# GRU tail of the last group: second chunk split into two half-width parts on separate PSUM bank sets, with a rearranged output blend

A Trainium2 kernel in raw Bass, reviewed for correctness before it was run.

## The reference

~~~python
import numpy as np
import jax
import jax.numpy as jnp
def _softmax(x, axis=-1):
    return jax.nn.softmax(x, axis=axis)
def _gelu(x):
    return jax.nn.gelu(x, approximate=True)
def _silu(x):
    return jax.nn.silu(x)
def _sigmoid(x):
    return jax.nn.sigmoid(x)
def _layernorm(x, axis=-1, eps=1e-05):
    m = jnp.mean(x, axis=axis, keepdims=True)
    v = jnp.var(x, axis=axis, keepdims=True)
    return (x - m) / jnp.sqrt(v + eps)
def _scatter_add(tgt, idx, src, axis=0):
    return tgt.at[idx].add(src)
def _segment_sum(src, seg, n):
    return jax.ops.segment_sum(src, seg, n)
kernel_name = 'mk_adj_preln_d1_adj_r2_369c6d'
def setup_inputs(seed: int=0):
    np.random.seed(seed)
    _w = jnp.asarray
    def _rec_inputs():
        import jax
        import jax.numpy as jnp
        _gk = jax.random.key(seed)
        x = 7.22e-05 + 1 * jax.random.normal(jax.random.fold_in(_gk, 1), (64, 128, 128), jnp.float32)
        _w = (1.0 + jnp.arange(128, dtype=jnp.float32)) ** (-0.5)
        _w = _w / _w.mean()
        _pij = jnp.clip(0.125 * _w[:, None] * _w[None, :], 0.0, 1.0)
        _a = jax.random.uniform(jax.random.fold_in(_gk, 2), (64, 128, 128)) < _pij
        _a = jnp.logical_or(_a, jnp.swapaxes(_a, -1, -2))
        _a = jnp.logical_or(_a, jnp.eye(128, dtype=bool))
        _af = _a.astype(jnp.float32)
        adj = _af
        return (x, adj)
    x, adj = _rec_inputs()
    def _L0_gnn_setup():
        import jax, jax.numpy as jnp
        import numpy as np
        from jax import lax
        DIM = 128
        EPS = 1e-05
        def _bn(h, g, b, m, v):
            scale = g / jnp.sqrt(v + EPS)
            return h * scale[None, :, None] + (b - m * scale)[None, :, None]
        def _conv1d(h, w, pad):
            return lax.conv_general_dilated(h, w, window_strides=(1,), padding=[(pad, pad)], dimension_numbers=('NCH', 'OIH', 'NCH'))
        key = jax.random.key(seed)
        ks = jax.random.split(key, 16)
        bs, n, d = (16, 1024, DIM)
        s = 0.05
        return {'x': jax.random.normal(ks[0], (bs, n, d), jnp.float32), 'mask': jnp.ones((bs, n, n), jnp.float32), 'w_se': jax.random.normal(ks[1], (3, d), jnp.float32) * s, 'b_se': jnp.zeros((3,), jnp.float32), 'conv1_w': jax.random.normal(ks[2], (d, d, 1), jnp.float32) * s, 'bn1_g': jnp.ones((d,), jnp.float32), 'bn1_b': jnp.zeros((d,), jnp.float32), 'bn1_m': jnp.zeros((d,), jnp.float32), 'bn1_v': jnp.ones((d,), jnp.float32), 'conv2_w': jax.random.normal(ks[3], (d, d, 17), jnp.float32) * s, 'bn2_g': jnp.ones((d,), jnp.float32), 'bn2_b': jnp.zeros((d,), jnp.float32), 'bn2_m': jnp.zeros((d,), jnp.float32), 'bn2_v': jnp.ones((d,), jnp.float32), 'w_msg': jax.random.normal(ks[4], (d, d), jnp.float32) * s, 'b_msg': jnp.zeros((d,), jnp.float32), 'w_ih': jax.random.normal(ks[5], (3 * d, 2 * d), jnp.float32) * s, 'b_ih': jnp.zeros((3 * d,), jnp.float32), 'w_hh': jax.random.normal(ks[6], (3 * d, d), jnp.float32) * s, 'b_hh': jnp.zeros((3 * d,), jnp.float32)}
    _L0_gnn_all = _L0_gnn_setup()
    _L0_gnn_in = {k: v for k, v in _L0_gnn_all.items() if k in ('w_se', 'b_se', 'conv1_w', 'bn1_g', 'bn1_b', 'bn1_m', 'bn1_v', 'conv2_w', 'bn2_g', 'bn2_b', 'bn2_m', 'bn2_v', 'w_msg', 'b_msg', 'w_ih', 'b_ih', 'w_hh', 'b_hh')}
    del _L0_gnn_all
    return {'x': x, 'adj': adj, 'L0_gnn_w_se': _L0_gnn_in['w_se'], 'L0_gnn_b_se': _L0_gnn_in['b_se'], 'L0_gnn_conv1_w': _L0_gnn_in['conv1_w'], 'L0_gnn_bn1_g': _L0_gnn_in['bn1_g'], 'L0_gnn_bn1_b': _L0_gnn_in['bn1_b'], 'L0_gnn_bn1_m': _L0_gnn_in['bn1_m'], 'L0_gnn_bn1_v': _L0_gnn_in['bn1_v'], 'L0_gnn_conv2_w': _L0_gnn_in['conv2_w'], 'L0_gnn_bn2_g': _L0_gnn_in['bn2_g'], 'L0_gnn_bn2_b': _L0_gnn_in['bn2_b'], 'L0_gnn_bn2_m': _L0_gnn_in['bn2_m'], 'L0_gnn_bn2_v': _L0_gnn_in['bn2_v'], 'L0_gnn_w_msg': _L0_gnn_in['w_msg'], 'L0_gnn_b_msg': _L0_gnn_in['b_msg'], 'L0_gnn_w_ih': _L0_gnn_in['w_ih'], 'L0_gnn_b_ih': _L0_gnn_in['b_ih'], 'L0_gnn_w_hh': _L0_gnn_in['w_hh'], 'L0_gnn_b_hh': _L0_gnn_in['b_hh']}
def reference(x, adj, L0_gnn_w_se, L0_gnn_b_se, L0_gnn_conv1_w, L0_gnn_bn1_g, L0_gnn_bn1_b, L0_gnn_bn1_m, L0_gnn_bn1_v, L0_gnn_conv2_w, L0_gnn_bn2_g, L0_gnn_bn2_b, L0_gnn_bn2_m, L0_gnn_bn2_v, L0_gnn_w_msg, L0_gnn_b_msg, L0_gnn_w_ih, L0_gnn_b_ih, L0_gnn_w_hh, L0_gnn_b_hh):
    import jax
    import jax.numpy as jnp
    def _L0_gnn_ref(x, mask, w_se, b_se, conv1_w, bn1_g, bn1_b, bn1_m, bn1_v, conv2_w, bn2_g, bn2_b, bn2_m, bn2_v, w_msg, b_msg, w_ih, b_ih, w_hh, b_hh):
        import jax, jax.numpy as jnp
        import numpy as np
        from jax import lax
        DIM = 128
        EPS = 1e-05
        def _bn(h, g, b, m, v):
            scale = g / jnp.sqrt(v + EPS)
            return h * scale[None, :, None] + (b - m * scale)[None, :, None]
        def _conv1d(h, w, pad):
            return lax.conv_general_dilated(h, w, window_strides=(1,), padding=[(pad, pad)], dimension_numbers=('NCH', 'OIH', 'NCH'))
        d = x.shape[-1]
        xc = jnp.transpose(x, (0, 2, 1))
        h = _bn(_conv1d(xc, conv1_w, 0), bn1_g, bn1_b, bn1_m, bn1_v)
        h = jax.nn.relu(h)
        h = _bn(_conv1d(h, conv2_w, 8), bn2_g, bn2_b, bn2_m, bn2_v)
        x_conv = jnp.transpose(jax.nn.relu(h + xc), (0, 2, 1))
        s = x @ w_se.T + b_se
        sq = jnp.sum(s * s, axis=-1)
        dist = sq[:, :, None] + sq[:, None, :] - 2.0 * jnp.einsum('bnd,bmd->bnm', s, s)
        A = jnp.exp(-dist) * mask
        msg = jax.nn.relu(x @ w_msg.T + b_msg)
        x_nmp = jnp.einsum('bnm,bmd->bnd', A, msg)
        x_in = jnp.concatenate([x_conv, x_nmp], axis=-1)
        gi = x_in @ w_ih.T + b_ih
        gh = x @ w_hh.T + b_hh
        gi_r, gi_z, gi_n = (gi[..., :d], gi[..., d:2 * d], gi[..., 2 * d:])
        gh_r, gh_z, gh_n = (gh[..., :d], gh[..., d:2 * d], gh[..., 2 * d:])
        r = jax.nn.sigmoid(gi_r + gh_r)
        z = jax.nn.sigmoid(gi_z + gh_z)
        nn_ = jnp.tanh(gi_n + r * gh_n)
        return (1.0 - z) * nn_ + z * x
    h = jnp.maximum(_layernorm(x, axis=-1), 0.0)
    x = x + _L0_gnn_ref(h, adj, L0_gnn_w_se, L0_gnn_b_se, L0_gnn_conv1_w, L0_gnn_bn1_g, L0_gnn_bn1_b, L0_gnn_bn1_m, L0_gnn_bn1_v, L0_gnn_conv2_w, L0_gnn_bn2_g, L0_gnn_bn2_b, L0_gnn_bn2_m, L0_gnn_bn2_v, L0_gnn_w_msg, L0_gnn_b_msg, L0_gnn_w_ih, L0_gnn_b_ih, L0_gnn_w_hh, L0_gnn_b_hh)
    return x
_drawn_inputs = setup_inputs
def setup_inputs(seed=0):
    import zlib
    import numpy as np
    out = dict(_drawn_inputs(seed))
    spreads = {'L0_gnn_b_se': (0.0, 0.8),
     'L0_gnn_bn1_g': (1.0, 0.6),
     'L0_gnn_bn1_b': (0.0, 0.481),
     'L0_gnn_bn1_m': (0.0, 0.454),
     'L0_gnn_bn1_v': (1.0, 0.6),
     'L0_gnn_bn2_g': (1.0, 0.6),
     'L0_gnn_bn2_b': (0.0, 0.748),
     'L0_gnn_bn2_m': (0.0, 0.692),
     'L0_gnn_bn2_v': (1.0, 0.6),
     'L0_gnn_b_msg': (0.0, 0.1),
     'L0_gnn_b_ih': (0.0, 0.28),
     'L0_gnn_b_hh': (0.0, 0.384)}
    factors = {}
    for name, (base, spread) in spreads.items():
        noise = np.random.default_rng([zlib.crc32(name.encode()), seed]).standard_normal(out[name].shape)
        drawn = base * np.exp(spread * noise) if base else spread * noise
        out[name] = jnp.asarray(drawn.astype(out[name].dtype))
    for name, factor in factors.items():
        out[name] = (out[name] * factor).astype(out[name].dtype)
    return out
~~~

## The kernel before

This version passed the check below.

Parts that the change does not touch are left out, as marked.

~~~python
from contextlib import ExitStack
import concourse.bass as bass
from concourse import mybir
F32 = mybir.dt.float32
F32R = mybir.dt.float32r
ALU = mybir.AluOpType
ACT = mybir.ActivationFunctionType
P = 128
NB = 64
GB = 8
NG = NB // GB
GW = GB * P
NCH = 2
CW = GW // NCH
TAPS = 17
EPS = 1e-5
HALF, QUART = P // 2, P // 4
CPAD = P + 8
UPAD = CPAD // 2
VPAD = QUART + 4
VN = QUART + 1
QW = QUART * GB
W16 = 0
BB, BA, BC, AB, AA, AC, CB, CA, CC = (1 + 4 * i for i in range(9))
NT = 37
CONV1 = NT
R, Z, N = 0, 1, 2
def IH(gate, part):
    return NT + 1 + 2 * gate + part
def HH(gate):
    return NT + 7 + gate
NBLK = NT + 10
SUBS = [
    [BB, BB + 1, BB + 2, BB + 3, W16], [BA, BA + 1, BA + 2, BA + 3, W16], [BC, BC + 1, BC + 2, BC + 3],
    [AB, AB + 1, AB + 2, AB + 3, W16], [AA, AA + 1, AA + 2, AA + 3, W16], [AC, AC + 1, AC + 2, AC + 3],
    [CB, CB + 1, CB + 2, CB + 3], [CA, CA + 1, CA + 2, CA + 3], [CC, CC + 1, CC + 2, CC + 3],
]
MW = P + 4
SLOT = 32
KD = 16
(G1, G2, B1, B2, M1, M2, V1, V2, BIR, BIZ, BIN, BHR, BHZ, BHN,
 SC1, SC2, C1B, C2B, HR, HZ, HN) = range(21)
NPAR = 14
def gnn_kernel(nc, x_nm, x_t, adj_t, w_in, w_conv, w_gate, par_in, row_in, out):
    ctx = ExitStack()
    with ctx:
        def sb(name, shape, dt=F32):
            return ctx.enter_context(nc.sbuf_tensor(name, shape, dt))
        def sem(name):
            return ctx.enter_context(nc.semaphore(name))
        ident = sb("ident", [P, P])
        par = sb("par", [P, 24])
        neg_half = sb("neg_half", [P, GB])
        row_raw = sb("row_raw", [33, 3 * MW])
        row_hi = sb("row_hi", [33, 3 * MW], F32R)
        row = sb("row", [P, 3 * MW], F32R)
        ones = sb("ones", [P, P], F32R)
        wt_hi = sb("wt_hi", [P, NBLK, P], F32R)
        wt_lo = sb("wt_lo", [P, NBLK, P], F32R)
        w_a = sb("w_a", [P, P + MW])
# ... lines 61 to 103 left out
        ps = ctx.enter_context(nc.psum_tensor("ps", [P, 8, CW], F32))
        x_landed, xh_landed, wa_landed, w2_landed, wg_landed, par_landed, row_landed, xt_landed, mask_landed = (
            sem("x_landed"), sem("xh_landed"), sem("wa_landed"), sem("w2_landed"), sem("wg_landed"),
            sem("par_landed"), sem("row_landed"), sem("xt_landed"), sem("mask_landed"))
        out_stored = [sem(f"out_stored{c}") for c in range(NCH)]
        pool_set, ident_ready, pool_par, par_ready, row_ready, pads_set = (
            sem("pool_set"), sem("ident_ready"), sem("pool_par"), sem("par_ready"), sem("row_ready"),
            sem("pads_set"))
        row_split, sums_ready, wt_hi_ready, wt_lo_ready = (
            sem("row_split"), sem("sums_ready"), sem("wt_hi_ready"), sem("wt_lo_ready"))
        stats_ready, mv_ready, pool_ln, rstd_ready, hn_ready = (
            sem("stats_ready"), sem("mv_ready"), sem("pool_ln"), sem("rstd_ready"), sem("hn_ready"))
        ht_ps, hf_ready, hg_ready, h_lo_ready = (
            sem("ht_ps"), sem("hf_ready"), sem("hg_ready"), sem("h_lo_ready"))
        conv1_ps, c_ready, u_ready, vtb_ready, vtu_ready = (
            sem("conv1_ps"), sem("c_ready"), sem("u_ready"), sem("vtb_ready"), sem("vtu_ready"))
        v_hib_ready, v_hiu_ready, v_lob_ready, v_lou_ready = (
            sem("v_hib_ready"), sem("v_hiu_ready"), sem("v_lob_ready"), sem("v_lou_ready"))
        conv2_ps, mbs_ready, mb_ready, y_ready, xc_hi_ready, xc_lo_ready = (
            sem("conv2_ps"), sem("mbs_ready"), sem("mb_ready"), sem("y_ready"), sem("xc_hi_ready"),
            sem("xc_lo_ready"))
        msg_ps, s_ready, msg_ready, pool_s, slots_ready, rows_ps, rows_ready = (
            sem("msg_ps"), sem("s_ready"), sem("msg_ready"), sem("pool_s"), sem("slots_ready"), sem("rows_ps"),
            sem("rows_ready"))
        dist_ps, e_ready, a_ready, nmp_ps, n_hi_ready, n_lo_ready = (
            sem("dist_ps"), sem("e_ready"), sem("a_ready"), sem("nmp_ps"), sem("n_hi_ready"), sem("n_lo_ready"))
        ghn_ps, r_ps, gin_ps, z_ps, ghn_ready, r_ready, z_ready = (
            sem("ghn_ps"), sem("r_ps"), sem("gin_ps"), sem("z_ps"), sem("ghn_ready"), sem("r_ready"),
            sem("z_ready"))
        rg_ready, v_ready, cand_ready, diff_ready, sum_ready, zd_ready, out_ready = (
            sem("rg_ready"), sem("v_ready"), sem("cand_ready"), sem("diff_ready"), sem("sum_ready"),
            sem("zd_ready"), sem("out_ready"))
        def every(first, count, step=2):
            return slice(first, first + step * (count - 1) + 1, step)
        def bank(i):
            return ps[:, i, :]
        def cols(c):
            return slice(c * CW, (c + 1) * CW)
        def quarter(i):
            return ps[:, i, 0:QW].rearrange("p (l b) -> p l b", b=GB)
        def stored(k, n=1):
            return wt_hi[:, k:k + n, :], wt_lo[:, k:k + n, :]
        raw16 = w2[:, 0:16, :].rearrange("p (k r) c -> p r k c", r=4)
        fbk = fb.rearrange("p (k r) c -> p r k c", r=2)
        fabk = fab.rearrange("p k r c -> p r k c")
        LOTS = [
            (w_a[:, 0:P].unsqueeze(1), CONV1, 1),
            (w2[:, 16:17, :], W16, 1),
            (fbb, BB, 4),
            (fbk[:, 0], BA, 4),
            (fbk[:, 1], BC, 4),
            (fabk[:, 0], AB, 4),
            (raw16[:, 0], AA, 4),
            (raw16[:, 2], AC, 4),
            (fabk[:, 1], CB, 4),
            (raw16[:, 1], CA, 4),
            (raw16[:, 3], CC, 4),
            (wg[:, 6:9, :], HH(0), 3),
            (wg[:, 0:6, :], IH(0, 0), 6),
        ]
        LOT_OF_SUB = [3, 4, 5, 6, 7, 8, 9, 10, 11]
        LOT_OF_GATES = len(LOTS)
        block = ctx.enter_context(nc.Block())
        @block.sync
        def _(sp):
            sp.dma_start(xin[:, 0:4, :], x_nm[0, :, 0:4, :]).then_inc(xh_landed, 16)
            sp.dma_start(xin[:, 4:8, :], x_nm[0, :, 4:8, :]).then_inc(x_landed, 16)
            sp.dma_start(w_a[:], w_in).then_inc(wa_landed, 16)
            sp.dma_start(w2[:], w_conv).then_inc(w2_landed, 16)
            sp.dma_start(wg, w_gate).then_inc(wg_landed, 16)
            sp.dma_start(mask[:], adj_t[0]).then_inc(mask_landed, 16)
            for g in range(NG):
                if g + 1 < NG:
                    sp.wait_ge(hn_ready, NCH * (g + 1))
                    sp.dma_start(xin[:], x_nm[g + 1]).then_inc(x_landed, 16)
                upto(sp, sum_ready, NCH * g)
                sp.dma_start(xt[:], x_t[g]).then_inc(xt_landed, 16)
                if g > 0:
                    for c in range(NCH):
                        sp.wait_ge(out_ready, NCH * (g - 1) + c + 1)
                        sp.dma_start(out[g - 1, :, cols(c)], ob[c]).then_inc(out_stored[c], 16)
                if g + 1 < NG:
                    sp.wait_ge(a_ready, NCH * (g + 1))
                    sp.dma_start(mask[:], adj_t[g + 1]).then_inc(mask_landed, 16)
            for c in range(NCH):
                sp.wait_ge(out_ready, NCH * (NG - 1) + c + 1)
                sp.dma_start(out[NG - 1, :, cols(c)], ob[c]).then_inc(out_stored[c], 16)
            for c in range(NCH):
                sp.wait_ge(out_stored[c], 16 * NG)
        @block.gpsimd
        def _(pool):
            pool.memset(ident[:], 0.0).then_inc(pool_set, 1)
            pool.memset(neg_half[:], -0.5).then_inc(pool_set, 1)
            pool.wait_ge(pool_set, 2)
            pool.affine_select(out=ident[:], in_=ident[:], compare_op=ALU.not_equal, fill=1.0, base=0,
                               pattern=[[-1, P]], channel_multiplier=1).then_inc(ident_ready, 1)
            pool.memset(row[:].bitcast(F32), 0.0).then_inc(row_ready, 1)
            pool.memset(ones[:].bitcast(F32), 0.0).then_inc(row_ready, 1)
            pool.wait_ge(row_ready, 2)
            pool.memset(ones[0:1, :].bitcast(F32), 1.0).then_inc(row_ready, 1)
            pool.memset(ones[32:33, :].bitcast(F32), 1.0).then_inc(row_ready, 1)
            pool.wait_ge(row_ready, 4)
            pool.memset(slots[:].bitcast(F32), 0.0).then_inc(pool_set, 1)
            pool.wait_ge(pool_set, 3)
            pool.memset(slots[:, 0, :, 14:16].bitcast(F32), 1.0).then_inc(pool_set, 1)
            pool.memset(slots[:, 1, :, 12:14].bitcast(F32), 1.0).then_inc(pool_set, 1)
            def ln_scale(g):
                pool.wait_ge(mv_ready, g + 1)
                upto(pool, hn_ready, NCH * g)
                pool.tensor_scalar(vpe[:], mv[:, :, 1], EPS, None, ALU.add).then_inc(pool_ln, 1)
                pool.tensor_scalar(nmean[:], mv[:, :, 0], -1.0, None, ALU.mult).then_inc(pool_ln, 1)
                pool.wait_ge(pool_ln, 3 * g + 2)
                pool.tensor_tensor(rstd[:], vpe[:], neg_half[:], ALU.pow).then_inc(pool_ln, 1)
                pool.wait_ge(pool_ln, 3 * g + 3)
                pool.tensor_tensor(nmr[:], nmean[:], rstd[:], ALU.mult).then_inc(rstd_ready, 1)
            def two(i):
                return par[:, i:i + 2]
            def affine():
                pool.wait_ge(par_landed, 16)
                pool.tensor_scalar(two(V1), two(V1), EPS, None, ALU.add).then_inc(pool_par, 1)
                pool.wait_ge(pool_par, 1)
                pool.tensor_tensor(two(SC1), two(V1), neg_half[:, 0:2], ALU.pow).then_inc(pool_par, 1)
                pool.wait_ge(pool_par, 2)
                pool.tensor_tensor(two(SC1), two(SC1), two(G1), ALU.mult).then_inc(pool_par, 1)
                pool.wait_ge(pool_par, 3)
                pool.tensor_tensor(two(C1B), two(M1), two(SC1), ALU.mult).then_inc(pool_par, 1)
                pool.wait_ge(pool_par, 4)
                pool.tensor_tensor(two(C1B), two(B1), two(C1B), ALU.subtract).then_inc(pool_par, 1)
                pool.tensor_tensor(two(HR), two(BIR), two(BHR), ALU.add).then_inc(pool_par, 1)
                pool.wait_ge(pool_par, 6)
                pool.tensor_scalar(two(HR), two(HR), 0.5, None, ALU.mult).then_inc(pool_par, 1)
                pool.tensor_scalar(par[:, HN:HN + 1], par[:, BHN:BHN + 1], 0.5, None,
                                   ALU.mult).then_inc(pool_par, 1)
            def distances(g):
                pool.wait_ge(s_ready, 2 * g + 2)
                upto(pool, rows_ps, g)
                left, right = slots[:, 0], slots[:, 1]
                def twice(a):
                    return a.unsqueeze(2).broadcast_to([P, GB, 2, 3])
                def six(a, first):
                    return a[:, :, first:first + 6].rearrange("p b (r k) -> p b r k", k=3)
                s = s_sb[:, :, 0:3]
                base = 10 * g
                pool.tensor_copy(six(left, 0), twice(s)).then_inc(pool_s, 1)
                pool.tensor_tensor(ssq[:], s, s, ALU.mult).then_inc(pool_s, 1)
                pool.wait_ge(pool_s, base + 2)
                pool.tensor_tensor(sq[:], ssq[:, :, 0], ssq[:, :, 1], ALU.add).then_inc(pool_s, 1)
                pool.tensor_tensor(six(left, 6), twice(s), six(left, 0), ALU.subtract).then_inc(pool_s, 1)
                pool.wait_ge(pool_s, base + 4)
                pool.tensor_tensor(sq[:], sq[:], ssq[:, :, 2], ALU.add).then_inc(pool_s, 1)
                halves = right[:, :, 0:12].rearrange("p b (r h k) -> p b r h k", r=2, h=2)
                hi = left[:, :, 0:6].rearrange("p b (r k) -> p b r k", k=3)
                lo = left[:, :, 6:12].rearrange("p b (r k) -> p b r k", k=3)
                pool.wait_ge(pool_s, base + 5)
                pool.tensor_scalar(sq[:], sq[:], -0.5, None, ALU.mult).then_inc(pool_s, 1)
                pool.tensor_copy(halves[:, :, :, 0, :], hi.bitcast(F32)).then_inc(pool_s, 1)
                pool.wait_ge(pool_s, base + 7)
# ... lines 261 to 266 left out
            def by_graphs(g, c):
                pool.wait_ge(hf_ready, NCH * g + c + 1)
                upto(pool, msg_ps, g)
                pool.tensor_copy(hg[:, :, c * HALF:(c + 1) * HALF],
                                 hf[g % 2][:, cols(c)].rearrange("p (n b) -> p b n", b=GB)).then_inc(hg_ready, 1)
            pool.wait_ge(pool_set, 5)
            ln_scale(0)
# ... lines 274 to 284 left out
        def _(act):
            act.dma_start(par[:, 0:NPAR], par_in).then_inc(par_landed, 16)
            act.dma_start(row_raw[0:1, :], row_in).then_inc(row_landed, 16)
            act.dma_start(row_raw[32:33, :], row_in).then_inc(row_landed, 16)
            def lot_high(n):
# ... lines 290 to 298 left out
                elif n == 11:
                    act.wait_ge(wg_landed, 16)
                act.activation(wt_hi[:, first:first + count, :], source, ACT.Copy).then_inc(wt_hi_ready, 1)
            def ln_rows(g):
                act.wait_ge(rstd_ready, g + 1)
# ... lines 304 to 309 left out
            def h_rows(g, c, src):
# ... lines 311 to 313 left out
                act.activation(h_hi[g % 2][:, cols(c)], bank(src), ACT.Relu)
                act.activation(hf[g % 2][:, cols(c)], bank(src), ACT.Relu).then_inc(hf_ready, 1)
            def conv1_rows(g, c, src):
                act.wait_ge(conv1_ps, NCH * g + c + 1)
# ... lines 318 to 320 left out
                act.activation(cp[:, 4 + c * HALF:4 + (c + 1) * HALF, :],
                               bank(src).rearrange("p (n b) -> p n b", b=GB), ACT.Relu,
                               bias=par[:, C1B:C1B + 1], scale=par[:, SC1:SC1 + 1]).then_inc(c_ready, 1)
            def v_high_b(g):
                act.wait_ge(c_ready, NCH * g + NCH)
# ... lines 326 to 337 left out
            def m_shared(g, i):
# ... lines 339 to 344 left out
                act.activation(mbs[i][:], ps[:, 0, 0:QW], ACT.Identity, scale=par[:, SC2:SC2 + 1],
                               **bias).then_inc(mbs_ready, 1)
            def messages(g):
                act.wait_ge(msg_ps, g + 1)
# ... lines 349 to 361 left out
            def exponent(g):
                act.wait_ge(dist_ps, g + 1)
                upto(act, nmp_ps, NCH * g)
                act.activation(aff[:].rearrange("p (q i) n -> p i q n", i=4),
                               ps[:, 3:7, 0:2 * P].rearrange("p i (q n) -> p i q n", n=P), ACT.Exp,
                               scale=2.0).then_inc(e_ready, 1)
            def n_high(g, c, src):
                act.wait_ge(nmp_ps, NCH * g + c + 1)
                upto(act, z_ps, NCH * g)
                act.activation(n_hi[:, :, 4 * c:4 * c + 4], bank(src).rearrange("p (b n) -> p n b", n=P),
                               ACT.Copy).then_inc(n_hi_ready, 1)
            def xc_high(g):
                act.wait_ge(y_ready, 7 * g + 7)
                for c in range(NCH):
                    act.activation(xc_hi[:, cols(c)], y[:, cols(c)], ACT.Relu).then_inc(xc_hi_ready, 1)
            def ghn_rows(g, c):
                act.wait_ge(ghn_ps, NCH * g + c + 1)
                upto(act, out_ready, NCH * (g - 1) + c + 1)
                act.activation(gn[c][:], bank(3), ACT.Identity, bias=par[:, HN:HN + 1],
                               scale=0.5).then_inc(ghn_ready, 1)
            def reset_rows(g, c):
                act.wait_ge(r_ps, NCH * g + c + 1)
                upto(act, rg_ready, NCH * (g - 1) + c + 1)
                act.activation(gr[c], bank(4), ACT.Tanh, bias=par[:, HR:HR + 1], scale=0.5).then_inc(r_ready, 1)
            def update_rows(g, c):
                act.wait_ge(z_ps, NCH * g + c + 1)
                upto(act, zd_ready, NCH * (g - 1) + c + 1)
                act.activation(gz[c], bank(6), ACT.Tanh, bias=par[:, HZ:HZ + 1], scale=0.5).then_inc(z_ready, 1)
            def candidate(g, c):
                act.wait_ge(v_ready, NCH * g + c + 1)
                act.activation(gn[c][:], gn[c][:], ACT.Tanh, bias=par[:, BIN:BIN + 1]).then_inc(cand_ready, 1)
            lot_high(0)
            ln_rows(0)
            h_rows(0, 0, 6)
            h_rows(0, 1, 3)
            act.wait_ge(row_landed, 32)
            act.wait_ge(row_ready, 2)
            act.activation(row[0:1, :], row_raw[0:1, :], ACT.Copy).then_inc(row_split, 1)
            act.activation(row_hi[32:33, :], row_raw[32:33, :], ACT.Copy).then_inc(row_split, 1)
            lot_high(1)
            lot_high(2)
            act.wait_ge(pool_par, 5)
            act.wait_ge(pads_set, 2)
            conv1_rows(0, 0, 0)
            conv1_rows(0, 1, 7)
            act.wait_ge(pads_set, 6)
            lot_high(3)
# ... lines 409 to 416 left out
            for g in range(NG):
                ahead = g + 1 < NG
                if g > 0:
                    update_rows(g - 1, 1)
                    candidate(g - 1, 1)
                factor_rows(g)
                m_shared(g, 0)
                exponent(g)
                if ahead:
                    ln_rows(g + 1)
                m_shared(g, 1)
                n_high(g, 0, 5)
                if ahead:
                    h_rows(g + 1, 0, 6)
                m_shared(g, 2)
                n_high(g, 1, 7)
                if ahead:
                    h_rows(g + 1, 1, 3)
                if g == 0:
                    act.wait_ge(pool_par, 8)
                ghn_rows(g, 0)
                xc_high(g)
                if ahead:
                    conv1_rows(g + 1, 0, 0)
                    conv1_rows(g + 1, 1, 7)
                    v_high_b(g + 1)
                reset_rows(g, 0)
                update_rows(g, 0)
                ghn_rows(g, 1)
                candidate(g, 0)
                if ahead:
                    messages(g + 1)
                    v_high_u(g + 1)
                reset_rows(g, 1)
            update_rows(NG - 1, 1)
            candidate(NG - 1, 1)
        @block.vector
        def _(dve):
            def stats_of(g, j):
                return dve.bn_stats(stats[:, j, :], xin[:, j, :])
            def moments(g):
                dve.wait_ge(stats_ready, g + 1)
                upto(dve, rstd_ready, g)
                for j in range(GB):
                    last = dve.bn_aggr(mv[:, j, :], stats[:, j, :])
                last.then_inc(mv_ready, 1)
            def ln_stats(g):
                dve.wait_ge(x_landed, 16 * (g + 1))
                for j in range(GB):
                    last = stats_of(g, j)
                last.then_inc(stats_ready, 1)
                moments(g)
            def lot_low(n):
                source, first, count = LOTS[n]
                dve.wait_ge(wt_hi_ready, n + 1)
                dve.tensor_tensor(wt_lo[:, first:first + count, :], source, wt_hi[:, first:first + count, :],
                                  ALU.subtract).then_inc(wt_lo_ready, 1)
            def h_low(g, c):
                dve.wait_ge(hf_ready, NCH * g + c + 1)
                upto(dve, z_ps, NCH * (g - 2) + c + 1)
                dve.tensor_tensor(h_lo[g % 2][:, cols(c)], hf[g % 2][:, cols(c)], h_hi[g % 2][:, cols(c)],
                                  ALU.subtract).then_inc(h_lo_ready, 1)
# ... lines 479 to 514 left out
            def join_b(g, t):
                if t == 0:
                    dve.wait_ge(mbs_ready, 3 * g + 1)
                    upto(dve, y_ready, 7 * (g - 1) + 1)
                dve.wait_ge(conv2_ps, 9 * g + 2 + t)
                dve.scalar_tensor_tensor(out=mb[:, :, t, :], in0=quarter(1 + t), scalar=par[:, SC2:SC2 + 1],
                                         in1=mbs[0][:].rearrange("p (l b) -> p l b", b=GB), op0=ALU.mult,
                                         op1=ALU.add).then_inc(mb_ready, 1)
            def add_h(g):
                dve.wait_ge(mb_ready, 2 * g + 2)
                upto(dve, xc_lo_ready, NCH * g)
                upto(dve, xc_hi_ready, NCH * g)
                dve.tensor_tensor(y[:].rearrange("p (j s b) -> p j s b", s=2, b=GB),
                                  hf[g % 2][:].rearrange("p (j s b) -> p j s b", s=2, b=GB),
                                  mb[:].rearrange("p l t b -> p (l t) b").unsqueeze(2).broadcast_to(
                                      [P, HALF, 2, GB]), ALU.add).then_inc(y_ready, 1)
            def y_at(s):
                return y[:].rearrange("p (l t s b) -> p l t s b", t=2, s=2, b=GB)[:, :, :, s, :]
            def add_shared(g, s):
                dve.wait_ge(mbs_ready, 3 * g + 2 + s)
                dve.wait_ge(y_ready, 7 * g + 1)
                dve.tensor_tensor(y_at(s), y_at(s),
                                  mbs[1 + s][:].rearrange("p (l b) -> p l b", b=GB).unsqueeze(2).broadcast_to(
                                      [P, QUART, 2, GB]), ALU.add).then_inc(y_ready, 1)
            def join_y(g, s, t):
                dve.wait_ge(conv2_ps, 9 * g + 3 * (1 + s) + 2 + t)
                dve.wait_ge(y_ready, 7 * g + 2 + 3 * s)
                at = y_at(s)[:, :, t, :]
                dve.scalar_tensor_tensor(out=at, in0=quarter(1 + t), scalar=par[:, SC2:SC2 + 1], in1=at,
                                         op0=ALU.mult, op1=ALU.add).then_inc(y_ready, 1)
            def xc_low(g, c):
                dve.wait_ge(xc_hi_ready, NCH * g + c + 1)
                upto(dve, z_ps, NCH * (g - 1) + c + 1)
                dve.scalar_tensor_tensor(out=xc_lo[:, cols(c)], in0=y[:, cols(c)], scalar=0.0, in1=xc_hi[:, cols(c)],
                                         op0=ALU.max, op1=ALU.subtract).then_inc(xc_lo_ready, 1)
            def masked(g, c):
                dve.wait_ge(e_ready, g + 1)
                dve.wait_ge(mask_landed, 16 * (g + 1))
                bs = slice(4 * c, 4 * c + 4)
                dve.tensor_tensor(aff[:, bs, :], aff[:, bs, :], mask[:, bs, :], ALU.mult).then_inc(a_ready, 1)
            def n_low(g, c, src):
                dve.wait_ge(n_hi_ready, NCH * g + c + 1)
                upto(dve, z_ps, NCH * g)
                bs = slice(4 * c, 4 * c + 4)
                dve.tensor_tensor(n_lo[:, :, bs], bank(src).rearrange("p (b n) -> p n b", n=P), n_hi[:, :, bs],
                                  ALU.subtract).then_inc(n_lo_ready, 1)
            def reset(g, c):
                dve.wait_ge(r_ready, NCH * g + c + 1)
                dve.wait_ge(ghn_ready, NCH * g + c + 1)
                dve.scalar_tensor_tensor(out=gn[c][:], in0=gr[c], scalar=1.0, in1=gn[c][:], op0=ALU.add,
                                         op1=ALU.mult).then_inc(rg_ready, 1)
                dve.wait_ge(rg_ready, NCH * g + c + 1)
                dve.wait_ge(gin_ps, NCH * g + c + 1)
                dve.tensor_tensor(gn[c][:], bank(5), gn[c][:], ALU.add).then_inc(v_ready, 1)
            def update(g, c):
                dve.wait_ge(cand_ready, NCH * g + c + 1)
                dve.tensor_tensor(gd[c], hf[g % 2][:, cols(c)], gn[c][:], ALU.subtract).then_inc(diff_ready, 1)
                dve.wait_ge(xt_landed, 16 * (g + 1))
                dve.tensor_tensor(gn[c][:], gn[c][:], xt[:, cols(c)], ALU.add).then_inc(sum_ready, 1)
                dve.wait_ge(z_ready, NCH * g + c + 1)
                dve.wait_ge(diff_ready, NCH * g + c + 1)
                dve.scalar_tensor_tensor(out=gd[c], in0=gz[c], scalar=1.0, in1=gd[c], op0=ALU.add,
                                         op1=ALU.mult).then_inc(zd_ready, 1)
                dve.wait_ge(zd_ready, NCH * g + c + 1)
                dve.wait_ge(sum_ready, NCH * g + c + 1)
                upto(dve, out_stored[c], 16 * g)
                dve.scalar_tensor_tensor(out=ob[c], in0=gd[c], scalar=0.5, in1=gn[c][:], op0=ALU.mult,
                                         op1=ALU.add).then_inc(out_ready, 1)
            dve.memset(cp[:, 0:4, :], 0.0).then_inc(pads_set, 1)
            dve.memset(cp[:, 4 + P:CPAD, :], 0.0).then_inc(pads_set, 1)
            for v in (v_hi, v_lo):
                dve.memset(v[:, :, 0:1, :].bitcast(F32), 0.0).then_inc(pads_set, 1)
                dve.memset(v[:, :, 1 + VN:VPAD, :].bitcast(F32), 0.0).then_inc(pads_set, 1)
            dve.wait_ge(xh_landed, 16)
            for j in range(4):
                stats_of(0, j)
            dve.wait_ge(x_landed, 16)
            for j in range(4, GB):
                last = stats_of(0, j)
            last.then_inc(stats_ready, 1)
            moments(0)
            lot_low(0)
            dve.wait_ge(w2_landed, 16)
            dve.tensor_tensor(fb, w2[:, 0:16:2, :], w2[:, 1:16:2, :], ALU.add).then_inc(sums_ready, 1)
            dve.wait_ge(sums_ready, 1)
            dve.tensor_tensor(fbb, fb[:, 0:8:2, :], fb[:, 1:8:2, :], ALU.add).then_inc(sums_ready, 1)
            h_low(0, 0)
            h_low(0, 1)
# ... lines 603 to 612 left out
            raw = w2[:, 0:16, :].rearrange("p (k r) c -> p k r c", r=4)
            dve.tensor_tensor(fab, raw[:, :, 0:2, :], raw[:, :, 2:4, :], ALU.add).then_inc(sums_ready, 1)
            level1(0)
            lot_low(5)
# ... lines 617 to 621 left out
            for g in range(NG):
# ... lines 623 to 638 left out
                n_low(g, 0, 5)
                if ahead:
                    h_low(g + 1, 0)
                add_shared(g, 1)
                n_low(g, 1, 7)
                join_y(g, 1, 0)
                if ahead:
                    h_low(g + 1, 1)
                join_y(g, 1, 1)
                xc_low(g, 0)
                xc_low(g, 1)
                if ahead:
                    level2_b(g + 1)
                    level1(g + 1)
                    v_low_b(g + 1)
                reset(g, 0)
                if ahead:
                    level2_u(g + 1)
                update(g, 0)
                if ahead:
                    v_low_u(g + 1)
                reset(g, 1)
            update(NG - 1, 1)
        @block.tensor
        def _(pe):
            def three(dst, blk, hi, lo, start, stop):
                pe.matmul(dst, wt_hi[:, blk, :], hi, start=start, stop=False)
                pe.matmul(dst, wt_hi[:, blk, :], lo, start=False, stop=False)
                return pe.matmul(dst, wt_lo[:, blk, :], hi, start=False, stop=stop)
            def h_transpose(g, c, dst):
                pe.wait_ge(hn_ready, NCH * g + c + 1)
                upto(pe, e_ready, g)
                for j in range(4):
                    last = pe.transpose(ps[:, dst, j * P:(j + 1) * P], hn[:, 4 * c + j, :], ident[:])
                last.then_inc(ht_ps, 1)
            def conv1(g, c, dst):
                pe.wait_ge(h_lo_ready, NCH * g + c + 1)
                if c == 0:
                    upto(pe, mbs_ready, 3 * g)
                else:
                    upto(pe, n_lo_ready, NCH * g)
                three(bank(dst), CONV1, h_hi[g % 2][:, cols(c)], h_lo[g % 2][:, cols(c)], True,
                      True).then_inc(conv1_ps, 1)
            def messages(g):
                pe.wait_ge(c_ready, NCH * g + 1)
                pe.wait_ge(hg_ready, NCH * g + NCH)
                upto(pe, y_ready, 7 * g)
                counts = (3, 3, 2)
                for k, count in enumerate(counts):
# ... lines 688 to 719 left out
            def sub_conv(g, q):
# ... lines 721 to 728 left out
                else:
                    if v == 0:
                        pe.wait_ge(v_lou_ready, 3 * g + (3 if i == 2 else 1))
                        pe.wait_ge(mbs_ready, 3 * g + i)
                    elif i == 1:
                        if v == 1:
                            pe.wait_ge(v_lou_ready, 3 * g + 2)
                        pe.wait_ge(mb_ready, 2 * g + v)
                    else:
                        pe.wait_ge(y_ready, 7 * g + 2 + v)
                dst = quarter(v)
                taps = SUBS[q]
# ... lines 741 to 743 left out
                last.then_inc(conv2_ps, 1)
            def gates_h(g, c, ahead):
                h = (h_hi[g % 2][:, cols(c)], h_lo[g % 2][:, cols(c)])
                if c == 0:
# ... lines 748 to 751 left out
                    if g == 0:
                        pe.wait_ge(wt_lo_ready, LOT_OF_GATES)
                else:
                    pe.wait_ge(ghn_ready, NCH * g + 1)
                three(bank(3), HH(N), *h, True, True).then_inc(ghn_ps, 1)
                if c:
                    pe.wait_ge(r_ready, NCH * g + 1)
                three(bank(4), HH(R), *h, True, False)
                if c:
                    pe.wait_ge(z_ready, NCH * g + 1)
                three(bank(6), HH(Z), *h, True, False)
            def gates_in(g, c):
                nm = [n[:, c * HALF:(c + 1) * HALF, :] for n in (n_hi, n_lo)]
                xc = (xc_hi[:, cols(c)], xc_lo[:, cols(c)])
                if c == 0:
                    pe.wait_ge(n_lo_ready, NCH * g + NCH)
                three(bank(4), IH(R, 1), *nm, False, False)
                if c:
                    pe.wait_ge(v_ready, NCH * g + 1)
                three(bank(5), IH(N, 1), *nm, True, False)
                three(bank(6), IH(Z, 1), *nm, False, False)
                pe.wait_ge(xc_lo_ready, NCH * g + c + 1)
                three(bank(4), IH(R, 0), *xc, False, True).then_inc(r_ps, 1)
                three(bank(5), IH(N, 0), *xc, False, True).then_inc(gin_ps, 1)
                three(bank(6), IH(Z, 0), *xc, False, True).then_inc(z_ps, 1)
            pe.wait_ge(ident_ready, 1)
            h_transpose(0, 0, 6)
            h_transpose(0, 1, 3)
            pe.wait_ge(wt_lo_ready, 1)
            conv1(0, 0, 0)
            conv1(0, 1, 7)
            pe.wait_ge(row_split, 3)
            pe.wait_ge(row_ready, 4)
            messages(0)
            for g in range(NG):
                ahead = g + 1 < NG
                sub_conv(g, 0)
                factor_transposes(g)
                sub_conv(g, 1)
                distance(g)
                sub_conv(g, 2)
                sub_conv(g, 3)
                sub_conv(g, 4)
                sub_conv(g, 5)
                gather(g, 0, 5)
                if ahead:
                    h_transpose(g + 1, 0, 6)
                sub_conv(g, 6)
                gather(g, 1, 7)
                if ahead:
                    h_transpose(g + 1, 1, 3)
                sub_conv(g, 7)
                sub_conv(g, 8)
                gates_h(g, 0, ahead)
                if ahead:
                    conv1(g + 1, 0, 0)
                    conv1(g + 1, 1, 7)
                gates_in(g, 0)
                gates_h(g, 1, ahead)
                if ahead:
                    messages(g + 1)
                gates_in(g, 1)
def upto(engine, semaphore, count):
    if count > 0:
        engine.wait_ge(semaphore, count)
def kernel(**inputs):
    import numpy as np
    import concourse.bacc as bacc
    from concourse.bass_utils import run_bass_kernel_spmd
    def given(name):
        return np.asarray(inputs["L0_gnn_" + name])
    x = np.asarray(inputs["x"]).reshape(NG, GB, P, P)
    adj = np.asarray(inputs["adj"]).reshape(NG, GB, P, P)
    arrays = {}
    arrays["x_nm"] = x.reshape(NG, GB, GB, 16, P).transpose(0, 3, 1, 2, 4).reshape(NG, P, GB, P)
    arrays["x_t"] = x.transpose(0, 3, 2, 1).reshape(NG, P, GW)
    arrays["adj_t"] = adj.transpose(0, 3, 1, 2)
    none = np.zeros((P, 1), x.dtype)
    arrays["w_in"] = np.concatenate(
        [given("conv1_w")[:, :, 0].T, given("w_msg").T, given("w_se").T, none], axis=1)
# ... lines 832 to 842 left out
    args = [nc.dram_tensor(k, v.shape, mybir.dt.from_np(v.dtype), kind="ExternalInput").ap()
            for k, v in arrays.items()]
    out = nc.dram_tensor("out", (NG, P, GW), F32, kind="ExternalOutput").ap()
# ... lines 846 to 849 left out
~~~

## The change

The last chunk of the last group has no following work to hide behind, so its gate matmuls, activations, blend and store run as one long serial chain. The change cuts that chunk into two parts of 256 columns, each with its own four PSUM banks, so that the engines overlap one part with the other and the first store leaves earlier. The blend is rewritten as `x + z*h + (1-z)*n`. The `z*h + x` half is done before the candidate arrives, and ScalarE computes `1-z` into the idle `hf[0]`.

~~~diff
--- before.py
+++ after.py
@@ -38,9 +38,9 @@
 MW = P + 4
 SLOT = 32
 KD = 16
 (G1, G2, B1, B2, M1, M2, V1, V2, BIR, BIZ, BIN, BHR, BHZ, BHN,
- SC1, SC2, C1B, C2B, HR, HZ, HN) = range(21)
+ SC1, SC2, C1B, C2B, HR, HZ, HN, HALVES) = range(22)
 NPAR = 14
 def gnn_kernel(nc, x_nm, x_t, adj_t, w_in, w_conv, w_gate, par_in, row_in, out):
     ctx = ExitStack()
     with ctx:
@@ -126,8 +126,9 @@
             sem("msg_ps"), sem("s_ready"), sem("msg_ready"), sem("pool_s"), sem("slots_ready"), sem("rows_ps"),
             sem("rows_ready"))
         dist_ps, e_ready, a_ready, nmp_ps, n_hi_ready, n_lo_ready = (
             sem("dist_ps"), sem("e_ready"), sem("a_ready"), sem("nmp_ps"), sem("n_hi_ready"), sem("n_lo_ready"))
+        half_set, keep_ready, kept_ready = sem("half_set"), sem("keep_ready"), sem("kept_ready")
         ghn_ps, r_ps, gin_ps, z_ps, ghn_ready, r_ready, z_ready = (
             sem("ghn_ps"), sem("r_ps"), sem("gin_ps"), sem("z_ps"), sem("ghn_ready"), sem("r_ready"),
             sem("z_ready"))
         rg_ready, v_ready, cand_ready, diff_ready, sum_ready, zd_ready, out_ready = (
@@ -138,8 +139,17 @@
         def bank(i):
             return ps[:, i, :]
         def cols(c):
             return slice(c * CW, (c + 1) * CW)
+        LAST = NCH * NG - 1
+        PART_BANKS = {1: (3, 4, 5, 6), 2: (0, 1, 2, 7)}
+        PW = CW // 2
+        def part_cols(p):
+            return slice(CW + (p - 1) * PW, CW + p * PW)
+        def local(p):
+            return slice((p - 1) * PW, p * PW)
+        def part_bank(i):
+            return ps[:, i, 0:PW]
         def quarter(i):
             return ps[:, i, 0:QW].rearrange("p (l b) -> p l b", b=GB)
         def stored(k, n=1):
             return wt_hi[:, k:k + n, :], wt_lo[:, k:k + n, :]
@@ -184,17 +194,20 @@
                         sp.dma_start(out[g - 1, :, cols(c)], ob[c]).then_inc(out_stored[c], 16)
                 if g + 1 < NG:
                     sp.wait_ge(a_ready, NCH * (g + 1))
                     sp.dma_start(mask[:], adj_t[g + 1]).then_inc(mask_landed, 16)
-            for c in range(NCH):
-                sp.wait_ge(out_ready, NCH * (NG - 1) + c + 1)
-                sp.dma_start(out[NG - 1, :, cols(c)], ob[c]).then_inc(out_stored[c], 16)
-            for c in range(NCH):
-                sp.wait_ge(out_stored[c], 16 * NG)
+            sp.wait_ge(out_ready, LAST)
+            sp.dma_start(out[NG - 1, :, cols(0)], ob[0]).then_inc(out_stored[0], 16)
+            for p in (1, 2):
+                sp.wait_ge(out_ready, LAST + p)
+                sp.dma_start(out[NG - 1, :, part_cols(p)], ob[1][:, local(p)]).then_inc(out_stored[1], 16)
+            sp.wait_ge(out_stored[0], 16 * NG)
+            sp.wait_ge(out_stored[1], 16 * (NG + 1))
         @block.gpsimd
         def _(pool):
             pool.memset(ident[:], 0.0).then_inc(pool_set, 1)
             pool.memset(neg_half[:], -0.5).then_inc(pool_set, 1)
+            pool.memset(par[:, HALVES:HALVES + 1], 0.5).then_inc(half_set, 1)
             pool.wait_ge(pool_set, 2)
             pool.affine_select(out=ident[:], in_=ident[:], compare_op=ALU.not_equal, fill=1.0, base=0,
                                pattern=[[-1, P]], channel_multiplier=1).then_inc(ident_ready, 1)
             pool.memset(row[:].bitcast(F32), 0.0).then_inc(row_ready, 1)
@@ -386,8 +399,27 @@
             def update_rows(g, c):
                 act.wait_ge(z_ps, NCH * g + c + 1)
                 upto(act, zd_ready, NCH * (g - 1) + c + 1)
                 act.activation(gz[c], bank(6), ACT.Tanh, bias=par[:, HZ:HZ + 1], scale=0.5).then_inc(z_ready, 1)
+            def part_ghn(p):
+                act.wait_ge(ghn_ps, LAST + p)
+                act.wait_ge(out_ready, NCH * (NG - 1))
+                act.activation(gn[1][:, local(p)], part_bank(PART_BANKS[p][0]), ACT.Identity,
+                               bias=par[:, HN:HN + 1], scale=0.5).then_inc(ghn_ready, 1)
+            def part_gates(p):
+                _, r_bank, _, z_bank = PART_BANKS[p]
+                act.wait_ge(r_ps, LAST + p)
+                act.activation(gr[1][:, local(p)], part_bank(r_bank), ACT.Tanh, bias=par[:, HR:HR + 1],
+                               scale=0.5).then_inc(r_ready, 1)
+                act.wait_ge(z_ps, LAST + p)
+                act.activation(gz[1][:, local(p)], part_bank(z_bank), ACT.Tanh, bias=par[:, HZ:HZ + 1],
+                               scale=0.5).then_inc(z_ready, 1)
+                act.wait_ge(z_ready, LAST + p)
+                act.activation(hf[0][:, local(p)], gz[1][:, local(p)], ACT.Identity, bias=par[:, HALVES:HALVES + 1],
+                               scale=-0.5).then_inc(keep_ready, 1)
+                act.wait_ge(v_ready, LAST + p)
+                act.activation(gn[1][:, local(p)], gn[1][:, local(p)], ACT.Tanh,
+                               bias=par[:, BIN:BIN + 1]).then_inc(cand_ready, 1)
             def candidate(g, c):
                 act.wait_ge(v_ready, NCH * g + c + 1)
                 act.activation(gn[c][:], gn[c][:], ACT.Tanh, bias=par[:, BIN:BIN + 1]).then_inc(cand_ready, 1)
             lot_high(0)
@@ -441,16 +473,22 @@
                     conv1_rows(g + 1, 1, 7)
                     v_high_b(g + 1)
                 reset_rows(g, 0)
                 update_rows(g, 0)
-                ghn_rows(g, 1)
+                if ahead:
+                    ghn_rows(g, 1)
+                else:
+                    part_ghn(1)
+                    part_ghn(2)
                 candidate(g, 0)
                 if ahead:
                     messages(g + 1)
                     v_high_u(g + 1)
-                reset_rows(g, 1)
-            update_rows(NG - 1, 1)
-            candidate(NG - 1, 1)
+                if ahead:
+                    reset_rows(g, 1)
+            act.wait_ge(half_set, 1)
+            for p in (1, 2):
+                part_gates(p)
         @block.vector
         def _(dve):
             def stats_of(g, j):
                 return dve.bn_stats(stats[:, j, :], xin[:, j, :])
@@ -579,8 +617,32 @@
                 dve.wait_ge(sum_ready, NCH * g + c + 1)
                 upto(dve, out_stored[c], 16 * g)
                 dve.scalar_tensor_tensor(out=ob[c], in0=gd[c], scalar=0.5, in1=gn[c][:], op0=ALU.mult,
                                          op1=ALU.add).then_inc(out_ready, 1)
+            def part_update(p):
+                here, gin_bank = local(p), PART_BANKS[p][2]
+                n, held = gn[1][:, here], gd[1][:, here]
+                dve.wait_ge(r_ready, LAST + p)
+                dve.wait_ge(ghn_ready, LAST + p)
+                dve.scalar_tensor_tensor(out=n, in0=gr[1][:, here], scalar=1.0, in1=n, op0=ALU.add,
+                                         op1=ALU.mult).then_inc(rg_ready, 1)
+                dve.wait_ge(rg_ready, LAST + p)
+                dve.wait_ge(gin_ps, LAST + p)
+                dve.tensor_tensor(n, part_bank(gin_bank), n, ALU.add).then_inc(v_ready, 1)
+                dve.wait_ge(z_ready, LAST + p)
+                dve.scalar_tensor_tensor(out=held, in0=gz[1][:, here], scalar=1.0, in1=hf[1][:, part_cols(p)],
+                                         op0=ALU.add, op1=ALU.mult).then_inc(zd_ready, 1)
+                dve.wait_ge(xt_landed, 16 * NG)
+                dve.wait_ge(zd_ready, LAST + p)
+                dve.scalar_tensor_tensor(out=held, in0=held, scalar=0.5, in1=xt[:, part_cols(p)], op0=ALU.mult,
+                                         op1=ALU.add).then_inc(sum_ready, 1)
+                dve.wait_ge(cand_ready, LAST + p)
+                dve.wait_ge(keep_ready, p)
+                dve.tensor_tensor(n, n, hf[0][:, here], ALU.mult).then_inc(kept_ready, 1)
+                dve.wait_ge(kept_ready, p)
+                dve.wait_ge(sum_ready, LAST + p)
+                dve.wait_ge(out_stored[1], 16 * (NG - 1))
+                dve.tensor_tensor(ob[1][:, here], held, n, ALU.add).then_inc(out_ready, 1)
             dve.memset(cp[:, 0:4, :], 0.0).then_inc(pads_set, 1)
             dve.memset(cp[:, 4 + P:CPAD, :], 0.0).then_inc(pads_set, 1)
             for v in (v_hi, v_lo):
                 dve.memset(v[:, :, 0:1, :].bitcast(F32), 0.0).then_inc(pads_set, 1)
@@ -656,10 +718,12 @@
                     level2_u(g + 1)
                 update(g, 0)
                 if ahead:
                     v_low_u(g + 1)
-                reset(g, 1)
-            update(NG - 1, 1)
+                if ahead:
+                    reset(g, 1)
+            for p in (1, 2):
+                part_update(p)
         @block.tensor
         def _(pe):
             def three(dst, blk, hi, lo, start, stop):
                 pe.matmul(dst, wt_hi[:, blk, :], hi, start=start, stop=False)
@@ -773,8 +837,38 @@
                 pe.wait_ge(xc_lo_ready, NCH * g + c + 1)
                 three(bank(4), IH(R, 0), *xc, False, True).then_inc(r_ps, 1)
                 three(bank(5), IH(N, 0), *xc, False, True).then_inc(gin_ps, 1)
                 three(bank(6), IH(Z, 0), *xc, False, True).then_inc(z_ps, 1)
+            def part_gates_h(p):
+                ghn_bank, r_bank, _, z_bank = PART_BANKS[p]
+                h = (h_hi[1][:, part_cols(p)], h_lo[1][:, part_cols(p)])
+                if p == 1:
+                    pe.wait_ge(ghn_ready, LAST)
+                else:
+                    pe.wait_ge(mbs_ready, 3 * NG)
+                    pe.wait_ge(y_ready, 7 * NG)
+                    pe.wait_ge(n_lo_ready, NCH * NG)
+                three(part_bank(ghn_bank), HH(N), *h, True, True).then_inc(ghn_ps, 1)
+                if p == 1:
+                    pe.wait_ge(r_ready, LAST)
+                three(part_bank(r_bank), HH(R), *h, True, False)
+                if p == 1:
+                    pe.wait_ge(z_ready, LAST)
+                three(part_bank(z_bank), HH(Z), *h, True, False)
+            def part_gates_in(p):
+                _, r_bank, gin_bank, z_bank = PART_BANKS[p]
+                first = HALF + (p - 1) * QUART
+                nm = [n[:, first:first + QUART, :] for n in (n_hi, n_lo)]
+                xc = (xc_hi[:, part_cols(p)], xc_lo[:, part_cols(p)])
+                three(part_bank(r_bank), IH(R, 1), *nm, False, False)
+                three(part_bank(z_bank), IH(Z, 1), *nm, False, False)
+                if p == 1:
+                    pe.wait_ge(v_ready, LAST)
+                three(part_bank(gin_bank), IH(N, 1), *nm, True, False)
+                pe.wait_ge(xc_lo_ready, NCH * NG)
+                three(part_bank(r_bank), IH(R, 0), *xc, False, True).then_inc(r_ps, 1)
+                three(part_bank(z_bank), IH(Z, 0), *xc, False, True).then_inc(z_ps, 1)
+                three(part_bank(gin_bank), IH(N, 0), *xc, False, True).then_inc(gin_ps, 1)
             pe.wait_ge(ident_ready, 1)
             h_transpose(0, 0, 6)
             h_transpose(0, 1, 3)
             pe.wait_ge(wt_lo_ready, 1)
@@ -806,12 +900,17 @@
                 if ahead:
                     conv1(g + 1, 0, 0)
                     conv1(g + 1, 1, 7)
                 gates_in(g, 0)
-                gates_h(g, 1, ahead)
-                if ahead:
+                if ahead:
+                    gates_h(g, 1, ahead)
                     messages(g + 1)
-                gates_in(g, 1)
+                    gates_in(g, 1)
+                else:
+                    for p in (1, 2):
+                        part_gates_h(p)
+                    for p in (1, 2):
+                        part_gates_in(p)
 def upto(engine, semaphore, count):
     if count > 0:
         engine.wait_ge(semaphore, count)
 def kernel(**inputs):
~~~

## The check

The check is the build for the chip, then a run in the instruction-level simulator with its race detector on. The run must end, and the outputs must be finite and agree with the reference within bounds. The ways it can end:

A. it passes
B. a data race: two accesses to the same memory (SBUF, PSUM or DRAM) that nothing orders, a PSUM bank conflict among them
C. a semaphore race: a wait that different increments can meet, or an increment or clear that is not ordered with a wait and can change what the wait sees
D. deadlock or hang: instructions wait on each other for ever, whether the build finds the cycle, the simulator stops, or the run times out
E. NaN or inf turns up in an output or on the way
F. wrong values: finite, but they differ from the reference by more than the check allows
G. a read of memory that was never written or still holds another tile's data, or an access out of bounds
H. the build refuses the kernel: no space, an operand or instruction that the hardware rules do not allow, or a check of the builder such as low-precision accumulation
I. the chip stops the program with an error

## The review, before the run

Constants: `LAST` = 15, `PW` = 256. `part_cols` gives 512:768 and 768:1024; `local` gives 0:256 and 256:512.

**PSUM banks, part 1 (3, 4, 5, 6).** These banks last held chunk (7,0).
- Bank 3 is rewritten after `pe.wait_ge(ghn_ready, LAST)`, bank 4 after `r_ready` 15 and bank 6 after `z_ready` 15.
- Bank 5 is rewritten after `v_ready` 15, which follows VectorE's read of it.
- Each wait names the last reader.

**PSUM banks, part 2 (0, 1, 2, 7).**
- Bank 0 was last read by `m_shared(7, 2)`, which makes `mbs_ready` 24 = `3 * NG`.
- Banks 1 and 2 were last read by the final `join_y` calls. `add_h`, two `add_shared` and four `join_y` give 7 per group, so 56 = `7 * NG`.
- Bank 7 was read by `n_high(7,1,7)` and then `n_low(7,1,7)`, giving `n_lo_ready` 16.
- Bank 2 is written only in `part_gates_in(2)`, after the same waits in PE order.
- `h_transpose`, `conv1` and `messages` do not run ahead in group 7, so nothing else claims these banks. Each accumulation group has a bank to itself, so no `start` clears another group's bits.

**Counts.** `ghn_ps`, `r_ps`, `z_ps`, `gin_ps`, `ghn_ready`, `r_ready`, `z_ready`, `rg_ready`, `v_ready`, `zd_ready`, `sum_ready`, `cand_ready` and `out_ready` all stand at 15 after (7,0). The parts bring them to 16 and 17, matching `LAST + p`. `diff_ready` stops at 15 and nothing waits for more. `keep_ready` and `kept_ready` run 1, 2.

**Stores.** `out_stored[1]` gets 7 × 16 = 112 in the loop, then 32, giving 144 = `16 * (NG + 1)`. `out_stored[0]` reaches 128. The part stores may overlap on one semaphore, but the final wait needs the whole total, as `row_landed` 32 already does. The 112 wait in `part_update(2)` was already met by seven completed stores before the part 1 store was issued.

**Deadlock.** ScalarE reaches `candidate(7,0)` only after `part_ghn(2)`. That needs `ghn_ps` 17, so PE must pass the `ghn_ready`, `r_ready` and `z_ready` 15 waits. All three are signalled earlier on ScalarE. `y_ready` 56 comes from VectorE before `reset(7,0)`. `part_gates_in(1)` waits for `v_ready` 15, which needs `r_ready`, `ghn_ready` and `gin_ps` 15. In the tail, `part_gates(1)` waits for `v_ready` 16, and VectorE reaches that with `r_ready`, `ghn_ready` and `gin_ps` 16. There is no cycle.

**Dropped waits.** `part_gates` no longer waits on `rg_ready` or `zd_ready` before overwriting `gr[1]` and `gz[1]`. `part_ghn` already waited for `out_ready` 14, and VectorE waited on both before that output, so the order holds transitively.

**`hf[0]` as scratch.** Group 7 uses `hf[1]`. The group 6 readers of columns 0:512 of `hf[0]` are all behind ScalarE:
- `update(6, 0)`: `out_ready` 14.
- `add_h(6)`: `y_ready` in `xc_high(6)`.
- `h_low(6)`: through `conv1_ps`.
- `by_graphs(6)`: through `hg_ready`, PE and `msg_ps`.

VectorE reads the scratch after `keep_ready`.

**Par column.** `HALVES` = 21 lies inside the 24 columns and is outside the `par[:, 0:NPAR]` DMA and every `two(...)` pair. ScalarE waits on `half_set` before using it.

**Indices.** `n_hi[:, 64+32(p-1) : +32, :]` is 32 × 8 = 256 columns, in the same node-major order as `part_cols(p)`. `quarter` already uses 256-column matmul outputs.

**Arithmetic.** With `gz = tanh(z/2)`, `held = 0.5*(gz+1)*h + x` and `keep = 0.5 - 0.5*gz = 1 - z`, so the output `held + n*keep` matches the reference. In-place steps on `n` and `held` each wait on their own semaphore.

**Least trust.** The definitions of `gr`, `gz`, `gd` and `ob` are not shown. The code slices them as `[:, local(p)]`, and `gd[1]` is now written before the candidate exists. They must be flat 512-column views. The old waits fit either disjoint storage or `gd` sharing with `gr`; the latter is still safe after `rg_ready`.

Chances: A 86%, B 5%, C 3%, D 1%, E 0.5%, F 1.5%, G 0.5%, H 2%, I 0.5%.
Forecast: A

## The result

The version passed the check. It also gave the right result on a Trainium2 chip.

## Which parts matter

Each of these was run through the same check:

- the change without its part at lines 583 to 661 (from `dve.memset(cp[:, 0:4, :], 0.0).then_inc(pads_set, 1)`) of the kernel before: failed with a data race ("RaceCondition: Single-core race (core 0) / READ(gate) without proper synchronization with prior op WRITE(gate) which is Activation instruction #342, but this READ is only synchronized with Activation instructions through #340. / Prior Instruction I-1154 : ACT Activation wait:S[z_ps]>=17 out=[dt.float32@gate_set+1792:[[4096, 128], [1, 256]]] in=[dt.float32@ps_set+3584:[[4096, 128], [1, 256]], dt.float32@par_set+19:[[24, 128], [1, 1]], 0.5, 0] func=ActivationFunctionType.Tanh  update:S[z_ready]++1")

## Why

**VectorE and ScalarE must change grain together.** This is the one place where a run decides. With lines 583 to 661 of the kernel before left unchanged, VectorE still runs `reset(7, 1)` and `update(7, 1)` at full width, while ScalarE already works in parts.

- `update(7, 1)` waits for `cand_ready` 16 and `z_ready` 16, both raised by part 1, then reads all 512 columns of `gz[1]`.
- Part 2's tanh on the z gate writes the other 256 columns and raises only `z_ready` 17. Nothing orders the two.
- The report fits. The prior write waits `S[z_ps]>=17`, reads `ps_set+3584` (7 × 512, bank 7) and writes 256 columns at `gate_set+1792`.
- If waits are not numbered, part 2's r tanh is #341, and #340 is part 1's candidate. The report says the read is ordered only through #340. It does not name the reading instruction, so that match is an inference.
- The r read in `reset(7, 1)` is not the reported one. Part 2's r tanh follows part 1's candidate, which waits for `v_ready` 16, so that read comes first. It would see old data in the second half.

`part_update` closes this because each read of `gr[1]` and `gz[1]` is 256 columns wide and waits for `LAST + p`.

**The printed address partly answers the review's open question.** Part 2 is the second half of `gz[1]`, so `gz[1]` begins at column 1536 of a 4096-column tensor and is sliced with step 1. The layouts of `gr`, `gd` and `ob` are not printed.

**Bank 5.** Part 1's candidate-input matmuls overwrite what VectorE read for chunk (7,0). The order comes from `pe.wait_ge(v_ready, LAST)`. The `ghn_ready`, `r_ready` and `z_ready` waits at 15 do not imply it, so dropping the line would let a matmul write bank 5 under VectorE's read (not run).

**Banks 0, 1, 2 and 7.** The waits `3 * NG` = 24, `7 * NG` = 56 and `NCH * NG` = 16 name the last readers. Earlier waits cover them too. PE has already waited for `n_lo_ready` 16 in `gates_in(7, 0)`. It has also waited for `z_ready` 15, which ScalarE raises after `m_shared(7, 2)` and after `xc_high(7)` waited for `y_ready` 56. These lines are therefore probably redundant (not run).

**`hf[0]` as scratch.** Group 7 uses `hf[1]`, and `act.wait_ge(out_ready, NCH * (NG - 1))` puts the write after `update(6, 0)`. Choosing columns 0:512 of `hf[1]` instead would race with the `diff_ready` read in `update(7, 0)` (not run).

**Counts.** Thirteen semaphores stand at 15 after chunk (7,0) and reach 17. `keep_ready` and `kept_ready` start at zero and are awaited at `p`. `out_stored[1]` collects 7 × 16 + 32 = 144 = `16 * (NG + 1)`. A final wait left at 128 would not cover both part stores (not run).

**Arithmetic.** With `gz = tanh(z/2)`, `held` is `0.5*(gz+1)*h + x` and `keep` is `0.5 - 0.5*gz`. Then `held + n*keep` equals `x + z*h + (1-z)*n`. The bias of 0.5 comes from column 21 of 24, and ScalarE waits for `half_set`.

**Not settled.** No wait was removed by itself, so no run shows which are needed. No timing is given, so whether the split shortens the tail is unknown.

## On a chip

This version also gave the right result on a Trainium2 chip, so for that run nothing stayed open. In general the Trainium skill's page "PSUM — Partial Sum Buffer" says two engines on one bank and quadrant at once raise an error and corrupt data. Protection here therefore rests on waits in the code such as `pe.wait_ge(v_ready, LAST)`, not on the timing of one run.

## The review in hindsight

The forecast was right. The deciding step was to take the thirteen gate and blend semaphores at their value after chunk (7,0), 15, and match the parts' increments with the waits: "The parts bring them to 16 and 17, matching `LAST + p`." The run with the VectorE part left out shows what a reader waiting for 16 and reading full width does.

The place given least trust, the views `gr`, `gz`, `gd` and `ob`, was a fair choice, as their definitions are not shown. The tool's address later supported flat step-1 columns for `gz[1]`.

One small point: the review credits banks 0, 1, 2 and 7 to the three waits in `part_gates_h(2)`. It does not note that `n_lo_ready` 16 in `gates_in(7, 0)` and `z_ready` 15 already imply them. The safety conclusion is unaffected.

## What to carry to other kernels

When a chunk is split into parts, check the width and the wait count of each engine that reads it against the writer: a full-width read needs the count of the last part, or a wait that implies it. A reader left at full width on the first part's count can race with the second part's write, as the run with VectorE unchanged shows. Where several DMAs in flight share one semaphore, a count below their full total does not show which of them has landed: the Trainium skill's page "DMA: Bandwidth & Descriptors" states that a later transfer's early completions can fill an intermediate count.
